# A change to a kernel

A Trainium2 kernel in Tile. Each change is traced through the code before it is run; then its result is given, and at the end why.

## The inputs

From the reference program:

~~~python
kernel_name = 'mk_conv_seq_d2_conv_nchw512_ba0c9a'
def setup_inputs(seed: int = 0):
    np.random.seed(seed)
    _w = jnp.asarray
    def _rec_inputs():
        import jax
        import jax.numpy as jnp
        _gk = jax.random.key(seed)
        x = -0.0003929 + 0.9999 * jax.random.normal(jax.random.fold_in(_gk, 1), (8, 512, 64, 64), jnp.float32)
        return x
    x = _rec_inputs()
    def _L0_conv_setup():
        import jax, jax.numpy as jnp
        import numpy as np
        B, C, H, W = (8, 512, 64, 64)
        K = 8
        def conv1x1(x, w, b):
            return jnp.einsum('bchw,oc->bohw', x, w) + b[None, :, None, None]
        def maxpool2x2(x):
            b, c, h, w = x.shape
            return x.reshape(b, c, h // 2, 2, w // 2, 2).max(axis=(3, 5))
        key = jax.random.key(seed)
        ks = jax.random.split(key, 9)
        Cqk, Cv = (C // K, C // 2)
        sc = lambda fan_in: 1.0 / np.sqrt(fan_in)
        return {'x': jax.random.normal(ks[0], (B, C, H, W), jnp.float32), 'Wf': jax.random.normal(ks[1], (Cqk, C), jnp.float32) * sc(C), 'bf': jnp.zeros((Cqk,), jnp.float32), 'Wg': jax.random.normal(ks[2], (Cqk, C), jnp.float32) * sc(C), 'bg': jnp.zeros((Cqk,), jnp.float32), 'Wh': jax.random.normal(ks[3], (Cv, C), jnp.float32) * sc(C), 'bh': jnp.zeros((Cv,), jnp.float32), 'Wv': jax.random.normal(ks[4], (C, Cv), jnp.float32) * sc(Cv), 'bv': jnp.zeros((C,), jnp.float32), 'gamma': jnp.float32(0.5)}
    _L0_conv_all = _L0_conv_setup()
    _L0_conv_in = {k: v for k, v in _L0_conv_all.items() if k in ('Wf', 'bf', 'Wg', 'bg', 'Wh', 'bh', 'Wv', 'bv', 'gamma', )}
    del _L0_conv_all
    def _L1_conv_setup():
        import jax, jax.numpy as jnp
        import numpy as np
        PARAM = 10.0
        EPS = 1e-10
        def delu(x):
            return PARAM * jax.nn.relu(x) + jnp.exp(PARAM * jnp.minimum(x, 0.0))
        key = jax.random.key(seed)
        ks = jax.random.split(key, 8)
        B, C, H, W = (8, 512, 64, 64)
        d = C // 8
        x = jax.random.normal(ks[0], (B, C, H, W), dtype=jnp.float32)
        wq = jax.random.normal(ks[1], (d, C), dtype=jnp.float32) * 0.02
        bq = jnp.zeros((d,), dtype=jnp.float32)
        wk = jax.random.normal(ks[2], (d, C), dtype=jnp.float32) * 0.02
        bk = jnp.zeros((d,), dtype=jnp.float32)
        wv = jax.random.normal(ks[3], (C, C), dtype=jnp.float32) * 0.02
        bv = jnp.zeros((C,), dtype=jnp.float32)
        gamma = jnp.zeros((1,), dtype=jnp.float32) + 0.5
        return {'x': x, 'wq': wq, 'bq': bq, 'wk': wk, 'bk': bk, 'wv': wv, 'bv': bv, 'gamma': gamma}
    _L1_conv_all = _L1_conv_setup()
    _L1_conv_in = {k: v for k, v in _L1_conv_all.items() if k in ('wq', 'bq', 'wk', 'bk', 'wv', 'bv', 'gamma', )}
    del _L1_conv_all
    return {
        "x": x,
        "L0_conv_Wf": _L0_conv_in["Wf"],
        "L0_conv_bf": _L0_conv_in["bf"],
        "L0_conv_Wg": _L0_conv_in["Wg"],
        "L0_conv_bg": _L0_conv_in["bg"],
        "L0_conv_Wh": _L0_conv_in["Wh"],
        "L0_conv_bh": _L0_conv_in["bh"],
        "L0_conv_Wv": _L0_conv_in["Wv"],
        "L0_conv_bv": _L0_conv_in["bv"],
        "L0_conv_gamma": _L0_conv_in["gamma"],
        "L1_conv_wq": _L1_conv_in["wq"],
        "L1_conv_bq": _L1_conv_in["bq"],
        "L1_conv_wk": _L1_conv_in["wk"],
        "L1_conv_bk": _L1_conv_in["bk"],
        "L1_conv_wv": _L1_conv_in["wv"],
        "L1_conv_bv": _L1_conv_in["bv"],
        "L1_conv_gamma": _L1_conv_in["gamma"],
    }
~~~

## The kernel

This version passes the check below. Parts that the changes do not touch are left out, as marked.

~~~python
from contextlib import ExitStack
import concourse.bass as bass
import concourse.tile as tile
from concourse import mybir
from concourse._compat import with_exitstack
from concourse.masks import make_identity
F32 = mybir.dt.float32
U16 = mybir.dt.uint16
AF = mybir.ActivationFunctionType
ALU = mybir.AluOpType
AX = mybir.AxisListType
PARAM = 10.0
EPS = 1e-10
P = 128
QP = 32
CH = 512
# ... lines 17 to 39 left out
):
    nc = tc.nc
    B, C, H, W = x.shape
    N = H * W
    D = WfT.shape[1]
    CV = WhT.shape[1]
    KT = C // P
    VT = CV // P
    NCHUNK = N // CH
    M = N // 4
    MT = M // P
    NT = CH // P
    TOTAL = B * NCHUNK
    HN = CH // 2
    xr = x.rearrange("b (k p) h w -> b p k (h w)", p=P)
# ... lines 55 to 70 stand in the diff
    w_kqk = const.tile([P, KT, 3 * D], F32, name="w_kqk")
    b_kq = const.tile([P, 2], F32, name="b_kq")
    b_v1 = const.tile([P, C], F32, name="b_v1")
    g1 = const.tile([P, 1], F32, name="g1")
    ident = const.tile([P, P], F32, name="ident")
    make_identity(nc, ident)
    two = const.tile([P, D], F32, name="two")
    nc.gpsimd.tensor_tensor(two, ident[:, 0:D], ident[:, D : 2 * D], ALU.add)
    ones = const.tile([P, P], F32, name="ones")
    nc.gpsimd.memset(ones, 1.0)
    kk = const.tile([P, CH], F32, name="kk")
    kb = const.tile([P, P], F32, name="kb")
    nc.gpsimd.memset(kb, 0.0)
    gb_v0 = const.tile([P, KT], F32, name="gb_v0")
    b10_kq = const.tile([P, 2], F32, name="b10_kq")
    def winograd_weights(name, a11, a12, a21, a22, shape):
        t = const.tile([P, 4] + shape, F32, name=name)
        s1, s2, s3, s4 = (t[:, i] for i in range(4))
        def form():
            nc.vector.tensor_tensor(s1, a21, a22, ALU.add)
            nc.vector.tensor_tensor(s2, s1, a11, ALU.subtract)
# ... lines 92 to 103 stand in the diff
    def load_late():
        nc.sync.dma_start(out=w_v, in_=WvT.rearrange("(k p) o -> p k o", p=P))
        nc.sync.dma_start(out=b_v0, in_=bv0.rearrange("(k p) -> p k", p=P))
        nc.sync.dma_start(out=g0, in_=gamma0.to_broadcast([P, 1]))
        nc.sync.dma_start(out=w_kqk[:, :, 0:D], in_=wkT.rearrange("(k p) o -> p k o", p=P))
        nc.sync.dma_start(out=w_kqk[:, :, D : 2 * D], in_=wqT.rearrange("(k p) o -> p k o", p=P))
        nc.sync.dma_start(out=w_kqk[:, :, 2 * D : 3 * D], in_=wkT.rearrange("(k p) o -> p k o", p=P))
        for e in range(2):
            nc.sync.dma_start(out=b_kq[e * D : (e + 1) * D, e : e + 1], in_=bk.rearrange("(p o) -> p o", o=1))
# ... lines 113 to 123 left out
    chk = const.tile([P, 2, TOTAL], F32, name="chk")
    def half(e):
        return slice(e * D, (e + 1) * D)
    def run(ctx, general):
        xa = ctx.enter_context(tc.tile_pool(name="xa", bufs=1))
# ... lines 129 to 135 stand in the diff
        temp = ctx.enter_context(tc.tile_pool(name="temp", bufs=7))
# ... lines 137 to 147 stand in the diff
        x_a, x_b = {}, {}
        def load_a(a):
            b, j = divmod(a, NCHUNK)
            if a == LEAD - 2:
                x_a[a] = xb.tile([P, KT, CH], F32, tag="xb", name=f"xa_{a}")
            elif a < LEAD - 2 and a % 3 < 2:
                if a == 0:
                    x_a["early"] = work1.tile([P, 2, KT, CH], F32, tag="E", name="x_early")
                x_a[a] = x_a["early"][:, a % 3]
            else:
                x_a[a] = xa.tile([P, KT, CH], F32, tag="xa", name=f"xa_{a}")
            if a == 0:
# ... lines 160 to 166 stand in the diff
            return TOTAL - NCHUNK <= s < TOTAL - 1
        def load_b(s):
            b, j = divmod(s, NCHUNK)
            if waits(s - 1) and s % 2:
                x_b[s] = xa.tile([P, KT, CH], F32, tag="xa", name=f"xb_{s}")
            else:
# ... lines 173 to 180 stand in the diff
            nc.vector.tensor_reduce(
                dst.rearrange("p (a b) -> p a b", b=W // 2),
                src.rearrange("p (a r b c) -> p a b r c", r=2, b=W // 2, c=2),
                AX.XY, ALU.max,
            )
        def image_of(a):
            b, j = divmod(a, NCHUNK)
            if j == 0 and b not in st:
                st[b] = {
                    "g": image.tile([P, MT // 2, P], F32, tag="g", name=f"g_{b}"),
                    "vT": image.tile([P, MT, CV], F32, tag="vT", name=f"vT_{b}"),
                    "ks": image.tile([P, NCHUNK], F32, tag="ks", name=f"ks_{b}"),
# ... lines 193 to 278 stand in the diff
            w = w.rearrange("p (h v n) -> p h v n", h=2, v=VT)
            nc.scalar.copy(w, vps[a].bitcast(U16).rearrange("p v (n h) -> p h v n", h=2))
        def turn_v(a):
            u = work1.tile([P, 2 * NT, P], U16, tag="u0", name=f"uv_{a}")[:, 0 : 2 * VT, :]
            turned_halves["v", a] = u
            nc.sync.dma_start_transpose(out=u, in_=halves["v", a])
        def join_v(a):
            b, j = divmod(a, NCHUNK)
            v = st[b]["vT"][:, j, :].bitcast(U16).rearrange("p (v c h) -> p h v c", v=VT, h=2)
            nc.scalar.copy(v, turned_halves["v", a].rearrange("p (h v) c -> p h v c", h=2))
# ... lines 289 to 294 left out
        def sums_of_v(b):
# ... lines 296 to 299 left out
            s1, s2, s3, s4 = (
                work1.tile([P, hm, P], F32, tag=f"S{i}", name=f"S{i}_{b}") for i in range(1, 5)
            )
            nc.gpsimd.tensor_tensor(s1, a21, a22, ALU.add)
            nc.gpsimd.tensor_tensor(s2, s1, a11, ALU.subtract)
            nc.gpsimd.tensor_tensor(s4, a12, s2, ALU.subtract)
            nc.gpsimd.tensor_tensor(s3, a11, a21, ALU.subtract)
# ... lines 307 to 313 stand in the diff
                es[s] = work1.tile([P, MT, CH], F32, tag="E", name=f"E_{s}")
            for e in range(2):
                nc.scalar.activation(es[s][:, 2 * i + e, :], sc[e], AF.Exp)
        def weigh_general(s, t):
            g = st[s // NCHUNK]["g"]
            sc = [bank(f"s_{s}_{t}_{e}") for e in range(2)]
            for e in range(2):
                nc.tensor.matmul(
                    sc[e], fs[s][half(e), bass.ts(t, P)], g[half(e), :, :], start=True, stop=True
# ... lines 323 to 328 left out
            if t == 0:
                es[s] = work1.tile([P, MT, CH], F32, tag="E", name=f"E_{s}")
# ... lines 331 to 338 left out
        def weigh_two(s, i):
# ... lines 340 to 352 left out
        def total(s):
# ... lines 354 to 358 left out
            for i in range(NT):
                nc.tensor.matmul(
                    pt[bass.ts(i, QP), :], ones[:, 0:QP], sums[s][:, 0, bass.ts(i, P)],
                    start=True, stop=True,
                )
        def invert(s):
            if by_quarters(s):
                rq[s] = work1.tile([P, P], F32, tag="rq", name=f"rq_{s}")
            else:
                rq[s] = rtots[s] = bank(f"rtot_{s}")
            nc.vector.reciprocal(rq[s], totals[s])
# ... lines 370 to 376 stand in the diff
            for i in range(NT):
                row = ident[:, i * QP : i * QP + 1].to_broadcast([P, P])
# ... lines 379 to 387 stand in the diff
            nc.scalar.activation(pt, rq[s], AF.Copy, accum_out=chk[:, 1, s : s + 1])
        def block(s, i, j):
            return es[s][:, bass.ts(i, MT // 2), bass.ts(j, HN)]
        def normalize_block(s, i, j):
            b = block(s, i, j)
            r = rtots[s][:, bass.ts(j, HN)].unsqueeze(1).to_broadcast([P, MT // 2, HN])
            nc.vector.tensor_tensor(b, b, r, ALU.mult)
        def sums_of_e(s, i):
            if i == 1:
                te[s] = {1: block(s, 0, 0), 2: block(s, 1, 0), 3: block(s, 1, 1)}
# ... lines 398 to 405 left out
            else:
                te[s][4] = blocks(f"T4_{s}", "T4")
                nc.vector.tensor_tensor(te[s][4], te[s][6], block(s, 1, 0), ALU.subtract)
        def attend(s, at, ts):
            v7, hm, m = st[s // NCHUNK]["v7"], MT // 2, {}
            def product(i):
                m[i] = bank(f"M{i}_{s}")[:, 0:HN]
                for k in range(hm):
                    nc.tensor.matmul(
                        m[i], v7[i][:, k, :], te[s][i][:, k, :], start=(k == 0), stop=(k == hm - 1)
                    )
# ... lines 417 to 424 stand in the diff
                m["u2"] = m["m1"][:, HN:CH]
# ... lines 426 to 433 stand in the diff
                o, u3 = os_[s], m["u3"][:, 0:HN]
                nc.vector.tensor_tensor(u3, m["u2"], m[7], ALU.add)
                nc.vector.tensor_tensor(o[:, 1, HN:CH], u3, m[5], ALU.add)
            def out_4():
                o, u3 = os_[s], m["u3"][:, 0:HN]
                nc.vector.tensor_tensor(o[:, 1, 0:HN], u3, m[4], ALU.subtract)
                nc.vector.tensor_tensor(to[s][:, 1], o[:, 1, HN:CH], to[s][:, 0], ALU.subtract)
                nc.vector.tensor_tensor(to[s][:, 2], o[:, 1, HN:CH], o[:, 0, HN:CH], ALU.subtract)
                nc.vector.tensor_tensor(to[s][:, 3], to[s][:, 1], o[:, 1, 0:HN], ALU.subtract)
            outs = {2: out_2, 6: out_6, 5: out_5, 7: out_7, 4: out_4}
# ... lines 444 to 447 left out
        def project(s, at, t, t_store):
# ... lines 449 to 451 left out
            def product(i):
                o, u = os_[s], to[s]
                b = {
                    1: o[:, 0, 0:HN], 2: o[:, 1, 0:HN], 3: o[:, 1, HN:CH],
                    4: u[:, 3], 5: u[:, 0], 6: u[:, 1], 7: u[:, 2],
                }[i]
                more = i in (6, 5, 3)
                if not more:
                    m[i] = bank(f"N{i}_{s}").rearrange("p (k n) -> p k n", k=2)
                a = m[1] if more else m[i]
                for k in range(2):
                    nc.tensor.matmul(
                        a[:, k, :], w_v7[i][:, bass.ts(k, P)], b, start=not more and k == 0,
                        stop=True, skip_group_check=more or k > 0,
                    )
# ... lines 467 to 474 left out
            def add(ij, i, op):
                nc.vector.tensor_tensor(of_x(*ij), of_x(*ij), m[i], op)
# ... lines 477 to 527 left out
            u = work1.tile([P, 2 * NT, P], U16, tag="u2", name=f"uk_{s}")
# ... lines 529 to 570 left out
        def gather(s, at, t, t_out):
            b, j = divmod(s, NCHUNK)
            G, m = st[b]["G"], {}
            def product():
                pg = m["pg"] = bank(f"pg_{s}")
                for t in range(NT):
                    nc.tensor.matmul(
                        pg[half(t % 2), :], kTs[s][:, t, :], xTs[s][:, t, :],
                        start=(t < 2), stop=(t >= NT - 2),
                    )
# ... lines 581 to 609 left out
        def turn_G_now(b, at, t):
            s = st[b]
            def product():
                pt = bank(f"pGT_{b}").rearrange("p (k d) -> p k d", d=P)[:, :, 0:D]
                for k in range(KT):
                    nc.tensor.matmul(
                        pt[:, k, :], s["G"][:, bass.ts(k, P)], two, start=True, stop=True
                    )
                gT = s["gT"] = work1.tile([P, KT, D], F32, tag="gT", name=f"gT_{b}")
                nc.scalar.mul(gT, pt, g1)
# ... lines 620 to 644 left out
        def make_KV(b, at, t, t_out):
            s = st[b]
            hc = C // 2
            def product():
                pkv = s["pkv"] = bank(f"pkv_{b}")
                for k in range(KT):
                    for h in range(2):
                        nc.tensor.matmul(
                            pkv[half(h), 0:hc], s["gT"][:, k, :], s["w_v1"][:, k, bass.ts(h, hc)],
                            start=(k == 0), stop=(k == KT - 1),
                        )
            def out():
                kv = s["kv"] = work1.tile([P, C], F32, tag="kv", name=f"kv_{b}")
                for h in range(2):
                    c = bass.ts(h, hc)
                    nc.vector.scalar_tensor_tensor(
                        kv[half(h), c], b_v1[half(h), c], s["ksum"][half(h)], s["pkv"][half(h), 0:hc],
                        ALU.mult, ALU.add,
                    )
                nc.gpsimd.tensor_copy(kv[half(1), 0:hc], kv[half(0), 0:hc])
                nc.vector.tensor_copy(kv[half(0), hc:C], kv[half(1), hc:C])
            at(t, product)
            at(t_out, out)
# ... lines 668 to 674 stand in the diff
                        qq[pair][:, bass.ts(i, P)], start=True, stop=True,
                    )
            def inversion():
                rd = work1.tile([P, P], F32, tag="rq", name=f"rq_pd_{pair}")
                nc.vector.reciprocal(rd, m["pd"])
                d = rows.tile([2 * NT, P], F32, tag="rn", name=f"rn_{pair}_row")
                nc.sync.dma_start(out=d, in_=rd[0 : P : QP // 2, :])
                rn = m["rn"] = scratch(f"rn_{pair}")
                for e in range(2):
                    row = d.rearrange("(i e) n -> e i n", e=2)[e : e + 1]
                    nc.sync.dma_start(
                        out=rn[half(e)].rearrange("p (i n) -> p i n", n=P),
                        in_=row.to_broadcast([D, NT, P]),
                    )
            def out():
                nc.vector.tensor_tensor(qq[pair], qq[pair], m["rn"], ALU.mult)
            at(t, product)
            at(t_invert, inversion)
            at(t_out, out)
        def finish(pair, ks, at, t, t_out):
            b, jp = divmod(pair, NCHUNK // 2)
            m = {}
            def product():
                kv = st[b]["kv"]
# ... lines 699 to 705 stand in the diff
                        )
                        nc.scalar.copy(y[:, i, e, :], pa)
            def out():
                nc.gpsimd.dma_start(
                    out=outr[b, :, ks[0] : ks[0] + 2, bass.ts(jp, 2 * CH)],
                    in_=m["y"].rearrange("p k e n -> p k (e n)"), accum_op=ALU.add,
                )
            at(t, product)
            if t_out is None:
                late["out"] = out
            else:
                at(t_out, out)
        def place(s, *tiles):
            b, j = divmod(s, NCHUNK)
            x_last[s] = []
            for t in tiles:
                k, n = len(x_last[s]), t.shape[1]
                nc.sync.dma_start(out=t, in_=outr[b, :, k : k + n, bass.ts(j, CH)])
# ... lines 724 to 730 stand in the diff
            ))
        def place_half(s, *tags):
            place(s, *(work1.tile([P, 2, CH], F32, tag=t, name=f"x1_{s}_{t}") for t in tags))
        def place_two(s):
            e = work1.tile([P, MT, CH], F32, tag="E", name=f"x1_{s}")
            place(s, e[:, 0:KT, :])
            place(s + 1, e[:, KT:MT, :])
        def divisors(pair):
            if "d" not in late:
                late["d"] = bank("d").rearrange("p (i t e) -> p i t e", t=NT, e=2)[:, 0 : NCHUNK // 2]
# ... lines 741 to 745 left out
        def invert_divisors(n):
            if n == 0:
                late["rd"] = small.tile([P, NCHUNK // 2, NT, 2], F32, tag="rd", name="rd")
# ... lines 749 to 761 left out
        def finish_last(pair, k):
            b, jp = divmod(pair, NCHUNK // 2)
            for e in range(2):
                pa = bank(f"pa_{pair}_{k}_{e}")
# ... lines 766 to 784 left out
        def step(s):
            here, after = 0 <= s < TOTAL, 0 <= s + 1 < TOTAL
            a = s + LEAD
            b, j = divmod(s, NCHUNK)
            b_c = b - 1
# ... lines 790 to 795 stand in the diff
                at(0.5, load_b, s)
            if TOTAL - NCHUNK <= s < TOTAL - 1:
                at(24.9, load_b, s + 1)
            if 0 <= a and a + 2 < LEAD:
                at(0.0, load_a, a + 2)
            if LEAD <= a + 1 < TOTAL:
                at(38.5, load_a, a + 1)
            if c_here and here and j == 0:
# ... lines 804 to 815 stand in the diff
            if 0 <= s - 1 < TOTAL:
                late_k = waits(s - 1)
                if late_k:
# ... lines 819 to 822 left out
                elif here:
# ... lines 824 to 842 left out
            if c_here and here and j == 0:
                at(3.6 if a < TOTAL else 0.2, start_kb, b_c)
                if a < TOTAL:
# ... lines 846 to 848 left out
                if a >= TOTAL:
                    make_KV(b_c, at, 21.4, 24.2)
            if s == TOTAL - NCHUNK:
                at(8.0, late["out"])
# ... lines 853 to 876 stand in the diff
                    at(18.7, turn_v, a - 1)
                    at(32.0, join_v, a - 1)
# ... lines 879 to 887 stand in the diff
                if here:
                    at(5.7, weigh_two, n, 0)
                    at(7.5, weigh_two, n, 2)
                    for m, t in ((2, 9.3), (4, 10.6), (6, 11.8), (8, 13.1)):
                        at(t, sum_of_e, n, m)
# ... lines 893 to 899 stand in the diff
                    t, t_invert = 19.55, 19.6
                else:
# ... lines 902 to 915 stand in the diff
                at(36.0, sums_of_e, n, 2)
            if here:
                project(s, at, 24.8, 37.6)
                if not waits(s):
                    at(35.0, features, s)
                    if s < TOTAL - 1:
# ... lines 922 to 937 left out
            first = TOTAL - NCHUNK
# ... lines 939 to 948 left out
            if s == TOTAL:
# ... lines 950 to 968 left out
                for i, p in enumerate(pairs):
# ... lines 970 to 974 left out
                    for h in range(2):
                        at(8.5 + 4 * i + 2 * h, store_last, p, h)
# ... lines 977 to 985 stand in the diff
            step(s)
    ENGINES = {
# ... lines 988 to 990 left out
    with ExitStack() as stack, tc.manual_schedule(engines=ENGINES):
        run(stack, general=False)
    least = const.tile([P, 1], F32, name="least")
    good = const.tile([P, 2 * TOTAL], F32, name="good")
    nc.vector.tensor_scalar(good, chk.rearrange("p c s -> p (c s)"), SAFE, None, ALU.is_lt)
    nc.vector.tensor_reduce(least, good, AX.X, ALU.min)
    with tc.tile_pool(name="row", bufs=1, space=bass.MemoryType.PSUM) as last:
# ... lines 998 to 1036 left out
~~~

## The check

Each version is built for the chip and then run in the instruction-level simulator with its race detector on. The run must end, and the outputs must be finite and agree with the reference within bounds. A version can fail by a data race, a semaphore race, a deadlock, NaN or inf, wrong values, a read of memory that it has not written, or a refusal by the build. The simulator fills memory that was never written with NaN and refuses most reads of bytes that still belong to an earlier tile. Tile gives a tile its slot at its first write; tiles of one tag take their slots in the order in which the code first writes them, while other ready work may be reordered; a deadlock over slots is found when the kernel is built.

## Change 1, to the kernel above

~~~diff
--- before.py
+++ after.py
@@ -55,16 +55,9 @@
     outr = out.rearrange("b (k p) h w -> b p k (h w)", p=P)
     wv1r = wvT.rearrange("(k p) o -> p k o", p=P)
     const = ctx.enter_context(tc.tile_pool(name="const", bufs=1))
-    w_fg = const.tile([P, KT, 2 * D], F32, name="w_fg")
-    nc.scalar.dma_start(out=w_fg[:, :, 0:D], in_=WfT.rearrange("(k p) o -> p k o", p=P))
-    nc.scalar.dma_start(out=w_fg[:, :, D : 2 * D], in_=WgT.rearrange("(k p) o -> p k o", p=P))
-    w_h = const.tile([P, KT, CV], F32, name="w_h")
-    nc.scalar.dma_start(out=w_h, in_=WhT.rearrange("(k p) o -> p k o", p=P))
+    w_p = const.tile([P, 20, P], F32, name="w_p")
     b_fg = const.tile([P, 1], F32, name="b_fg")
-    nc.scalar.dma_start(out=b_fg[0:D], in_=bf.rearrange("(p o) -> p o", o=1))
-    nc.scalar.dma_start(out=b_fg[D : 2 * D], in_=bg.rearrange("(p o) -> p o", o=1))
     b_h = const.tile([P, VT], F32, name="b_h")
-    nc.scalar.dma_start(out=b_h, in_=bh.rearrange("(k p) -> p k", p=P))
     w_v = const.tile([P, VT, C], F32, name="w_v")
     b_v0 = const.tile([P, KT], F32, name="b_v0")
     g0 = const.tile([P, 1], F32, name="g0")
@@ -92,12 +85,39 @@
             nc.vector.tensor_tensor(s3, a11, a21, ALU.subtract)
             nc.vector.tensor_tensor(s4, a12, s2, ALU.subtract)
         return {1: a11, 2: a12, 3: s4, 4: a22, 5: s1, 6: s2, 7: s3}, form
-    w_h7, form_w_h7 = winograd_weights(
-        "w_h7",
-        *(w_h[:, bass.ts(j, KT // 2), bass.ts(i, P)] for i in range(2) for j in range(2)),
-        [KT // 2, P],
-    )
-    form_w_h7()
+    def product_weights(w_fg, w_h, spare):
+        a = {(i, k): (w_fg if i == 0 else w_h)[:, k, (i - 1) * P * (i > 0) :][:, 0:P] for i in range(3) for k in range(KT)}
+        w = {p: w_p[:, p - 1, :] for p in range(1, 21)}
+        g, h, q, t, u = (spare[:, i, :] for i in range(5))
+        def add(out, x, y):
+            nc.vector.tensor_tensor(out, x, y, ALU.add)
+        def less(out, x, y):
+            nc.vector.tensor_tensor(out, x, y, ALU.subtract)
+        nc.scalar.copy(w[18], a[0, 3])
+        nc.scalar.copy(w[17], a[2, 1])
+        nc.scalar.copy(w[11], a[1, 3])
+        nc.scalar.mul(w[12], a[1, 1], -1.0)
+        add(h, a[0, 0], a[0, 2])
+        add(u, a[0, 1], a[0, 3])
+        add(w[8], a[1, 0], a[1, 2])
+        add(g, a[2, 0], a[2, 1])
+        less(w[20], w[8], h)
+        add(w[3], a[0, 3], w[20])
+        less(w[1], g, w[3])
+        less(w[2], w[8], g)
+        add(q, a[2, 1], a[2, 3])
+        less(w[4], w[3], q)
+        less(w[14], a[2, 2], w[2])
+        less(w[5], a[0, 2], w[2])
+        less(w[7], q, a[1, 3])
+        less(w[9], a[1, 2], a[1, 1])
+        less(w[6], w[9], a[0, 2])
+        less(t, a[1, 2], a[0, 2])
+        less(w[10], t, w[7])
+        less(w[13], a[0, 1], w[20])
+        less(w[16], a[2, 2], w[7])
+        less(w[19], a[2, 3], a[1, 3])
+        add(w[15], u, w[6])
     w_v7, form_w_v7 = winograd_weights(
         "w_v7", *(w_v[:, j, bass.ts(i, C // 2)] for i in range(2) for j in range(2)), [C // 2]
     )
@@ -129,7 +149,6 @@
         xb = ctx.enter_context(tc.tile_pool(name="xb", bufs=1))
         yc = ctx.enter_context(tc.tile_pool(name="yc", bufs=2))
         image = ctx.enter_context(tc.tile_pool(name="image", bufs=2))
-        fpool = ctx.enter_context(tc.tile_pool(name="fpool", bufs=9))
         qpool = ctx.enter_context(tc.tile_pool(name="qpool", bufs=5))
         work1 = ctx.enter_context(tc.tile_pool(name="work1", bufs=1))
         work = ctx.enter_context(tc.tile_pool(name="work", bufs=2))
@@ -137,11 +156,29 @@
         turned = ctx.enter_context(tc.tile_pool(name="turned", bufs=1))
         small = ctx.enter_context(tc.tile_pool(name="small", bufs=4))
         rows = ctx.enter_context(tc.tile_pool(name="rows", bufs=2, space=bass.MemoryType.DRAM))
-        psum = ctx.enter_context(tc.tile_pool(name="psum", bufs=8, space=bass.MemoryType.PSUM))
-        def bank(name):
-            return psum.tile([P, CH], F32, tag="m", name=name)
+        spilled = ctx.enter_context(tc.tile_pool(name="spilled", bufs=12, space=bass.MemoryType.DRAM))
+        psum = ctx.enter_context(tc.tile_pool(name="psum", bufs=1, space=bass.MemoryType.PSUM))
+        ring = {"next": 0, "wide": 0}
+        def bank(name, tag=None):
+            if tag is None:
+                tag = f"m{ring['next'] % ring['size']}"
+                ring["next"] += 1
+            return psum.tile([P, CH], F32, tag=tag, name=name)
+        def wide(name, i):
+            return bank(name, None if i < 4 or ring["size"] == 8 else f"m{i}")
         def scratch(name):
             return temp.tile([P, CH], F32, tag="t", name=name)
+        if not general:
+            w_fg = work1.tile([P, VT, CH], F32, tag="o", name="w_fg").rearrange("p v n -> p (v n)")
+            w_fg = w_fg[:, 0:CH].rearrange("p (k n) -> p k n", k=KT)
+            nc.scalar.dma_start(out=w_fg[:, :, 0:D], in_=WfT.rearrange("(k p) o -> p k o", p=P))
+            nc.scalar.dma_start(out=w_fg[:, :, D : 2 * D], in_=WgT.rearrange("(k p) o -> p k o", p=P))
+            w_h = work1.tile([P, 2, CH], F32, tag="r", name="w_h").rearrange("p i n -> p (i n)")
+            w_h = w_h.rearrange("p (k n) -> p k n", k=KT)
+            nc.scalar.dma_start(out=w_h, in_=WhT.rearrange("(k p) o -> p k o", p=P))
+            nc.scalar.dma_start(out=b_fg[0:D], in_=bf.rearrange("(p o) -> p o", o=1))
+            nc.scalar.dma_start(out=b_fg[D : 2 * D], in_=bg.rearrange("(p o) -> p o", o=1))
+            nc.scalar.dma_start(out=b_h, in_=bh.rearrange("(k p) -> p k", p=P))
         def blocks(name, tag):
             return work1.tile([P, 4, HN], F32, tag=tag, name=name)
         LEAD = NCHUNK + 1
@@ -160,7 +197,7 @@
                 for k in range(KT):
                     nc.sync.dma_start(out=x_a[a][:, k, :], in_=xr[b, :, k, bass.ts(j, CH)])
             else:
-                if a == 1:
+                if a == 1 and not general:
                     nc.gpsimd.tensor_copy(x_a[a][0:1, 0, 0:1], w_fg[0:1, 0, 2 * D - 1 : 2 * D])
                 nc.sync.dma_start(out=x_a[a], in_=xr[b, :, :, bass.ts(j, CH)])
         def waits(s):
@@ -173,8 +210,8 @@
                 x_b[s] = xb.tile([P, KT, CH], F32, tag="xb", name=f"xb_{s}")
             nc.sync.dma_start(out=x_b[s], in_=xr[b, :, :, bass.ts(j, CH)])
         st = {}
-        fgs, fs, vps = {}, {}, {}
-        th, hs, es, sums, totals, rq, rtots, te, os_, to = ({} for _ in range(10))
+        fs, vps, spills = {}, {}, {}
+        th, es, sums, totals, rq, rtots, te, os_, to = ({} for _ in range(9))
         pxs, x_last, stored, late = [], {}, {}, {}
         kTs, xTs, pks, qq, halves, turned_halves = ({} for _ in range(6))
         def pool(dst, src):
@@ -193,86 +230,145 @@
                     "G": image.tile([P, C], F32, tag="G", name=f"G_{b}"),
                 }
             return st[b]
-        def a_fg(a, at, t, t_f, t_g):
-            j = a % NCHUNK
-            def product():
-                fg = fgs[a] = bank(f"fg_{a}")
-                for k in range(KT):
-                    nc.tensor.matmul(
-                        fg, w_fg[:, k, :], x_a[a][:, k, :], start=(k == 0), stop=(k == KT - 1)
-                    )
+        B_SLOT = {
+            "v18": 0, "v14": 1, "v11": 2, "v8": 3, "v13": 4, "v19": 5,
+            "v12": 6, "v10": 7, "v21": 8, "v16": 9, "v20": 10, "v17": 11,
+        }
+        B_SUMS = (
+            ("v18", "b00", "b31", ALU.subtract), ("v14", "b00", "b01", ALU.add),
+            ("v8", "b01", "b21", ALU.subtract), ("v11", "b00", "v8", ALU.add),
+            ("v20", "b01", "b31", ALU.add), ("v20", "b11", "v20", ALU.subtract),
+            ("v17", "b00", "b10", ALU.subtract), ("v10", "b20", "v17", ALU.subtract),
+            ("v13", "b31", "v10", ALU.add), ("v19", "b30", "b31", ALU.add),
+            ("v12", "v8", "v10", ALU.subtract), ("v21", "b20", "v11", ALU.subtract),
+            ("v16", "b11", "v12", ALU.subtract), ("v17", "b30", "v17", ALU.add),
+        )
+        OPERAND = {
+            1: "b00", 2: "v11", 3: "v18", 4: "b31", 5: "v8", 6: "v12", 7: "v13", 8: "v14", 9: "v21",
+            10: "v10", 11: "v19", 12: "v16", 13: "b11", 14: "b21", 15: "b10", 16: "b20", 17: "v20",
+            18: "v17", 19: "v17", 20: "v20",
+        }
+        CHAIN = {
+            1: "A", 2: "A", 5: "A", 6: "A", 9: "A", 15: "A", 18: "A",
+            3: "B", 4: "B", 7: "B", 10: "B", 12: "B",
+            8: "C", 13: "C", 20: "C",
+            14: "E", 17: "E",
+            11: "D", 16: "D", 19: "D",
+        }
+        HEADS = {1: "m4", 3: "m5", 8: "m6", 14: "m7", 11: "m7"}
+        def parity(t, r):
+            return t.rearrange("p (y r w) -> p r y w", r=2, w=W)[:, r]
+        def a_conv(a, at, here):
+            b, j = divmod(a, NCHUNK)
+            v, slots, chains, acc = {}, {}, {}, {}
+            def rows_of(t):
+                return t.rearrange("p (y w) -> p y w", w=W)
+            def operand(name):
+                if name not in v:
+                    if name[0] == "b":
+                        v[name] = parity(x_a[a][:, int(name[1]), :], int(name[2]))
+                    else:
+                        t, i = divmod(B_SLOT[name], 2)
+                        if s_early and a % 2:
+                            t, i = B_SLOT[name] // 4, B_SLOT[name] % 4
+                            if t not in slots:
+                                slots[t] = blocks(f"v{t}_{a}", f"T{t + 1}")
+                        elif t not in slots:
+                            slots[t] = work1.tile([P, 2, HN], F32, tag=f"B{t}", name=f"v{t}_{a}")
+                        v[name] = rows_of(slots[t][:, i, :])
+                return v[name]
+            s_early = a < LEAD - 1
+            def sums(first, last):
+                for i, (to_, x, y, op) in enumerate(B_SUMS[first:last]):
+                    e = nc.vector if s_early and first == 0 else nc.gpsimd
+                    e.tensor_tensor(operand(to_), operand(x), operand(y), op)
+            def product(p):
+                c = CHAIN[p]
+                if p in HEADS:
+                    chains[c] = bank(f"{c}_{a}", HEADS[p])[:, 0:HN]
+                nc.tensor.matmul(
+                    rows_of(chains[c]), w_p[:, p - 1, :], operand(OPERAND[p]), start=p in HEADS,
+                    stop=True, skip_group_check=True,
+                )
+            def h(r, n):
+                return acc["h"][:, n, r - 1, :]
+            def into(to_, c, op):
+                nc.vector.tensor_tensor(to_, to_, chains[c], op)
+            def first_20():
+                acc["h"] = work1.tile([P, 2, VT, HN], F32, tag="h", name=f"h_{a}")
+                nc.scalar.activation(h(2, 0), chains["A"], AF.Identity, bias=b_h[:, 1:2])
+            def first_01():
+                acc["fg"] = scratch(f"fg_{a}")[:, 0:HN]
+                nc.scalar.copy(acc["fg"], chains["B"])
+            def first_11_21():
+                for r in (1, 2):
+                    nc.scalar.activation(h(r, 1), chains["C"], AF.Identity, bias=b_h[:, r - 1 : r])
+            def first_10():
+                nc.scalar.activation(h(1, 0), chains["D"], AF.Identity, bias=b_h[:, 0:1])
+            def last_01():
+                nc.vector.scalar_tensor_tensor(
+                    acc["fg"], chains["C"], b_fg, acc["fg"], ALU.add, ALU.subtract
+                )
             def out_g():
-                gp = work1.tile([P, P], F32, tag="gp", name=f"gp_{a}")
-                pool(gp[D : 2 * D, :], fgs[a][D : 2 * D, :])
-                nc.vector.tensor_scalar(
-                    image_of(a)["g"][half(j % 2), j // 2, :], gp[D : 2 * D, :], b_fg[D : 2 * D],
-                    None, ALU.add,
+                g = acc["fg"]
+                up = slice(D, 2 * D)
+                nc.vector.scalar_tensor_tensor(
+                    g[up], chains["A"][up], b_fg[up], acc["fg"][up], ALU.add, ALU.max
+                )
+                g = g.rearrange("p (n c) -> p c n", c=2)
+                nc.vector.tensor_tensor(
+                    image_of(a)["g"][half(j % 2), j // 2, :], g[up, 0], g[up, 1], ALU.max
                 )
             def out_f():
-                fg = fgs[a]
-                f = fs[a] = fpool.tile([P, CH], F32, tag="f", name=f"f_{a}")
-                for e in range(2):
-                    nc.scalar.activation(f[half(e)], fg[0:D], AF.Identity, bias=b_fg[0:D])
-            at(t, product)
-            at(t_f, out_f)
-            at(t_g, out_g)
-        def a_h(a, at, t_sums, t, t_out_3, t_pool):
-            hk = KT // 2
-            def sums_of_x():
-                b11, b12, b21, b22 = (
-                    x_a[a][:, bass.ts(i, hk), bass.ts(j, HN)] for i in range(2) for j in range(2)
-                )
-                ta, tb = blocks(f"tha_{a}", "T2"), blocks(f"thb_{a}", "T3")
-                t1, t2, t3, t4 = (u[:, bass.ts(i, hk), :] for u in (ta, tb) for i in range(2))
-                nc.gpsimd.tensor_tensor(t1, b12, b11, ALU.subtract)
-                nc.gpsimd.tensor_tensor(t2, b22, t1, ALU.subtract)
-                nc.gpsimd.tensor_tensor(t3, b22, b12, ALU.subtract)
-                nc.gpsimd.tensor_tensor(t4, t2, b21, ALU.subtract)
-                th[a] = {1: b11, 2: b21, 3: b22, 4: t4, 5: t1, 6: t2, 7: t3}
-            m = {}
-            def product(i):
-                m[i] = bank(f"H{i}_{a}")[:, 0:HN]
-                for k in range(hk):
-                    nc.tensor.matmul(
-                        m[i], w_h7[i][:, k, :], th[a][i][:, k, :], start=(k == 0), stop=(k == hk - 1)
-                    )
-            def copy_1():
-                u = m["m1"] = scratch(f"h1_{a}")
-                nc.scalar.copy(u[:, 0:HN], m[1])
-            def out_1():
-                h = hs[a] = blocks(f"h_{a}", "T4").rearrange("p (v j) n -> p v (j n)", v=VT)
-                nc.vector.tensor_tensor(h[:, 0, 0:HN], m["m1"][:, 0:HN], m[2], ALU.add)
-            def out_2():
-                h, u, w = hs[a], m["m1"], scratch(f"h2_{a}")
-                u2, u3 = u[:, HN:CH], w[:, 0:HN]
-                nc.vector.tensor_tensor(u2, u[:, 0:HN], m[6], ALU.add)
-                nc.vector.tensor_tensor(h[:, 0, HN:CH], u2, m[5], ALU.add)
-                nc.vector.tensor_tensor(h[:, 0, HN:CH], h[:, 0, HN:CH], m[3], ALU.add)
-                m["u2"], m["u3"] = u2, u3
-            def out_3():
-                h, u2, u3 = hs[a], m["u2"], m["u3"]
-                nc.vector.tensor_tensor(u3, u2, m[7], ALU.add)
-                nc.vector.tensor_tensor(h[:, 1, HN:CH], u3, m[5], ALU.add)
-                nc.vector.tensor_tensor(h[:, 1, 0:HN], u3, m[4], ALU.subtract)
+                f = acc["f"] = scratch(f"fs_{a}")
+                nc.scalar.activation(
+                    parity(f[0:D], 0), rows_of(chains["A"][0:D]), AF.Identity, bias=b_fg[0:D]
+                )
+                nc.scalar.copy(parity(f[0:D], 1), rows_of(acc["fg"][0:D]))
+                spills[a] = f
             def out_pool():
                 vp = vps[a] = work1.tile([P, VT, P], F32, tag="vp", name=f"vp_{a}")
-                for v in range(VT):
-                    pool(vp[:, v, :], hs[a][:, v, :])
-            at(t_sums, sums_of_x)
-            for i, n in ((1, 0), (2, 2), (3, 3), (6, 5), (5, 6), (7, 7), (4, 8)):
-                at(t + 0.86 * n, product, i)
-            at(t + 2.0, copy_1)
-            at(t + 4.45, out_1)
-            at(t + 6.1, out_2)
-            at(t_out_3, out_3)
-            if t_pool is None:
-                late["pool", a] = out_pool
+                m = scratch(f"hm_{a}").rearrange("p (v n) -> p v n", v=VT)
+                nc.vector.tensor_tensor(m, acc["h"][:, 0], acc["h"][:, 1], ALU.max)
+                m = m.rearrange("p v (n c) -> p c v n", c=2)
+                nc.vector.tensor_tensor(vp, m[:, 0], m[:, 1], ALU.max)
+            if s_early:
+                at(0.0, sums, 0, 4)
             else:
-                at(t_pool, out_pool)
-        def bias_v(a):
-            for v in range(VT):
-                vp = vps[a][:, v, :]
-                nc.scalar.activation(vp, vp, AF.Identity, bias=b_h[:, v : v + 1])
+                at(3.7, sums, 0, 4)
+            at(3.8, sums, 4, 14)
+            for i, (t, ps) in enumerate((
+                (17.87, (1, 3, 8)), (19.5, (2, 4, 14, 17)), (21.3, (5, 7, 11)), (28.3, (6, 10)),
+                (30.0, (9, 12, 13, 20)), (33.0, (16, 19, 15, 18)),
+            )):
+                for n, p in enumerate(ps):
+                    at(t + 0.01 * n, product, p)
+            at(18.0, first_20)
+            at(18.02, first_01)
+            at(18.04, first_11_21)
+            at(19.9, lambda: into(h(2, 1), "A", ALU.subtract))
+            at(19.91, lambda: into(h(2, 1), "B", ALU.subtract))
+            at(19.92, lambda: into(h(2, 1), "E", ALU.add))
+            at(22.6, lambda: into(acc["fg"], "A", ALU.add))
+            at(22.62, lambda: into(h(2, 0), "B", ALU.add))
+            at(23.6, first_10)
+            at(29.3, lambda: into(h(1, 1), "A", ALU.subtract))
+            at(29.32, lambda: into(h(1, 0), "B", ALU.add))
+            at(32.0, lambda: into(h(1, 0), "A", ALU.add))
+            at(32.02, lambda: into(h(1, 1), "B", ALU.subtract))
+            at(32.1, last_01)
+            at(33.5, lambda: into(h(2, 0), "D", ALU.add))
+            at(33.56, out_g)
+            at(34.2, out_f)
+            at(38.4, out_pool)
+        def store_f(a):
+            d = fs[a] = spilled.tile([D, CH], F32, tag="f", name=f"fd_{a}")
+            nc.sync.dma_start(out=d, in_=spills.pop(a)[0:D])
+        def load_f(n):
+            f = work1.tile([P, CH], F32, tag="f", name=f"f_{n}")
+            for e in range(2):
+                nc.sync.dma_start(out=f[half(e)], in_=fs[n])
+            fs[n] = f
         def split_v(a):
             w = work1.tile([P, 2, CH], U16, tag="w0", name=f"wv_{a}").rearrange("p h n -> p (h n)")
             w = halves["v", a] = w[:, 0 : 2 * CV]
@@ -307,7 +403,7 @@
             st[b]["v7"] = {1: a11, 2: a12, 3: s4, 4: a22, 5: s1, 6: s2, 7: s3}
         def weigh(s, i):
             g = st[s // NCHUNK]["g"]
-            sc = [bank(f"s_{s}_{i}_{e}") for e in range(2)]
+            sc = [wide(f"s_{s}_{i}_{e}", 2 * i + e) for e in range(2)]
             for e in range(2):
                 nc.tensor.matmul(sc[e], g[half(e), i, :], fs[s][half(e), :], start=True, stop=True)
             if i == 0:
@@ -370,7 +466,7 @@
         def spread_inverses(s):
             d = rows.tile([NT, P], F32, tag="rd", name=f"rd_{s}")
             nc.sync.dma_start(out=d, in_=rq[s][0:P:QP, :])
-            u = rtots[s] = scratch(f"rb_{s}")
+            u = rtots[s] = work1.tile([P, CH], F32, tag="rb", name=f"rb_{s}")
             nc.sync.dma_start(out=u, in_=d.rearrange("(o i) n -> o (i n)", o=1).to_broadcast([P, CH]))
         def spread_now(s):
             rtots[s] = bank(f"rtot_{s}")
@@ -379,9 +475,6 @@
                 nc.tensor.matmul(
                     rtots[s][:, bass.ts(i, P)], row, rq[s], start=True, stop=True
                 )
-        def keep_inverses(s):
-            u, rtots[s] = rtots[s], bank(f"rtot_{s}")
-            nc.scalar.copy(rtots[s], u)
         def look(s):
             pt = totals[s]
             nc.scalar.activation(pt, pt, AF.Copy, accum_out=chk[:, 0, s : s + 1])
@@ -417,8 +510,11 @@
                 if i == 1:
                     m["m1"] = scratch(f"m1_{s}")
                     nc.scalar.copy(m["m1"][:, 0:HN], m[1])
+                if i == 3:
+                    os_[s] = work1.tile([P, VT, CH], F32, tag="o", name=f"o_{s}")
+                    nc.scalar.copy(os_[s][:, 0, HN:CH], m[3])
             def out_2():
-                o = os_[s] = work1.tile([P, VT, CH], F32, tag="o", name=f"o_{s}")
+                o = os_[s]
                 nc.vector.tensor_tensor(o[:, 0, 0:HN], m["m1"][:, 0:HN], m[2], ALU.add)
             def out_6():
                 m["u3"] = scratch(f"u3_{s}")
@@ -426,8 +522,8 @@
                 nc.vector.tensor_tensor(m["u2"], m["m1"][:, 0:HN], m[6], ALU.add)
             def out_5():
                 o = os_[s]
-                nc.vector.tensor_tensor(o[:, 0, HN:CH], m["u2"], m[5], ALU.add)
-                nc.vector.tensor_tensor(o[:, 0, HN:CH], o[:, 0, HN:CH], m[3], ALU.add)
+                nc.vector.tensor_tensor(o[:, 0, HN:CH], o[:, 0, HN:CH], m["u2"], ALU.add)
+                nc.vector.tensor_tensor(o[:, 0, HN:CH], o[:, 0, HN:CH], m[5], ALU.add)
                 to[s] = blocks(f"to_{s}", "T1")
                 nc.vector.tensor_tensor(to[s][:, 0], o[:, 0, HN:CH], o[:, 0, 0:HN], ALU.subtract)
             def out_7():
@@ -668,7 +764,7 @@
         def normalize(pair, at, t, t_invert, t_out):
             m = {}
             def product():
-                pd = m["pd"] = bank(f"pd_{pair}")[:, 0:P]
+                pd = m["pd"] = bank(f"pd_{pair}", "m4")[:, 0:P]
                 for i in range(NT):
                     nc.tensor.matmul(
                         pd[bass.ts(i, QP), :], kb[:, D - QP // 2 : D + QP // 2],
@@ -699,7 +795,7 @@
                 y = m["y"] = yc.tile([P, 2, 2, CH], F32, tag="y", name=f"y_{pair}_{ks[0]}")
                 for i, k in enumerate(ks):
                     for e in range(2):
-                        pa = bank(f"pa_{pair}_{k}_{e}")
+                        pa = wide(f"pa_{pair}_{k}_{e}", 2 * k + e)
                         hf = half(1 - e)
                         nc.tensor.matmul(
                             pa, kv[hf, bass.ts(k, P)], qq[pair][hf, :], start=True, stop=True
@@ -724,7 +820,11 @@
                 stored.setdefault(s, []).append((t, k, n))
                 x_last[s] += [t[:, i, :] for i in range(n)]
         def place_first(s):
-            place(s, *(fpool.tile([P, 1, CH], F32, tag="f", name=f"x1_{s}_{k}") for k in range(KT)))
+            place(s, *(
+                work1.tile([P, 2, HN], F32, tag=f"B{k}", name=f"x1_{s}_{k}").rearrange(
+                    "p (o i) n -> p o (i n)", o=1
+                ) for k in range(KT)
+            ))
         def place_small(s, tag):
             place(s, *(
                 work1.tile([P, 1, CH], F32, tag=f"{tag}{k}", name=f"x1_{s}_{k}") for k in range(KT)
@@ -790,6 +890,7 @@
             c_here = 0 <= b_c < B
             pair = (b_c * NCHUNK + j) // 2
             work = []
+            ring["size"] = 4 if a < TOTAL else 8
             def at(t, fn, *args):
                 work.append((t, len(work), fn, args))
             if here and s <= TOTAL - NCHUNK:
@@ -804,12 +905,11 @@
                 at(0.6, load_wv1, b_c)
             if here:
                 ts = {
-                    1: (0.0, None), 2: (1.7, 3.5), 3: (3.9, None), 6: (14.4, 16.1), 5: (16.2, 20.5),
+                    1: (0.0, None), 2: (1.7, 4.0), 3: (3.9, None), 6: (14.4, 16.1), 5: (16.2, 20.5),
                     7: (17.9, 21.8), 4: (19.6, 22.5),
                 }
                 if s == 0:
                     ts.update({5: (4.0, 4.6), 6: (4.1, 4.5), 7: (4.2, 4.7), 4: (4.3, 4.8)})
-                    at(0.2, late["pool", LEAD - 1])
                 attend(s, at, ts)
                 at(-0.6, sums_of_e, s, 3)
                 at(0.3, sums_of_e, s, 4)
@@ -853,24 +953,23 @@
             if c_here and here and j == 1 and a <= TOTAL:
                 make_KV(b_c, at, 5.5, 5.55)
             if c_here and here and j == 0:
-                normalize(pair, at, 17.87 if a < TOTAL else 12.65, 22.6 if a < TOTAL else 13.7, 38.6)
+                normalize(pair, at, 16.15 if a < TOTAL else 12.65, 16.18 if a < TOTAL else 13.7, 38.6)
             if c_here and here and j % 2 == 1 and j < NCHUNK - 1:
-                normalize(pair + 1, at, 16.15 if a <= TOTAL else 12.65, 22.6 if a <= TOTAL else 13.7, 38.6)
+                normalize(pair + 1, at, 16.15 if a <= TOTAL else 12.65, 16.18 if a < TOTAL else 22.6 if a <= TOTAL else 13.7, 38.6)
             if c_here and here and j % 2 == 1:
                 cover = a == TOTAL
                 finish(pair, (0, 1), at, 21.4 if cover else 9.2, 24.9 if cover else 22.6)
                 finish(pair, (2, 3), at, 32.4 if cover else 10.9, None if cover else 22.7)
             if 0 <= a < TOTAL:
-                a_h(
-                    a, at, 19.7, 29.1, 38.2 if here else 36.9,
-                    None if s in (-2, -1) else 38.4 if here else 37.8,
-                )
-                a_fg(a, at, 21.3, 28.35 if here and j == 0 else 26.0, 29.0 if s == -1 else 24.8)
+                a_conv(a, at, here)
+                at(36.95, store_f, a)
+            if 0 <= s + 2 < TOTAL and s >= -1:
+                at(10.0, load_f, s + 2)
+            if s == -2:
+                at(20.0, load_f, 0)
             if 0 <= a - 1 < TOTAL:
                 early = a == NCHUNK
-                at(25.0 if early else 18.5, bias_v, a - 1)
                 if early:
-                    at(24.87, late["pool", a - 1])
                     at(29.2, a_turn, a - 1)
                 else:
                     at(18.6, split_v, a - 1)
@@ -879,9 +978,9 @@
                 if a % NCHUNK == 0:
                     at(29.25 if early else 39.0, sums_of_v, (a - 1) // NCHUNK)
             if s == -2:
-                at(31.2, weigh_two, 0, 0)
-                at(31.3, weigh_two, 0, 2)
-                for m, t in ((2, 33.6), (4, 33.7), (6, 35.3), (8, 35.4)):
+                at(34.3, weigh_two, 0, 0)
+                at(34.4, weigh_two, 0, 2)
+                for m, t in ((2, 34.5), (4, 34.6), (6, 35.3), (8, 35.4)):
                     at(t, sum_of_e, 0, m)
             if after:
                 n = s + 1
@@ -893,7 +992,7 @@
                 if not here:
                     t, t_invert = 24.85, 24.86
                 elif s == 0:
-                    t, t_invert = 25.7, 25.75
+                    t, t_invert = 24.75, 24.76
                 elif a == TOTAL:
                     t, t_invert = 21.2, 22.6
                 elif a > TOTAL and s % 2 == 0:
@@ -902,14 +1001,13 @@
                     t, t_invert = 16.1 if j % 2 == 1 and c_here else 17.85, 18.0
                 at(t, total, n)
                 at(t_invert, invert, n)
-                if n < 2:
-                    at(27.4 if n else 29.15, spread_now, n)
+                if n < 1:
+                    at(29.15, spread_now, n)
                 elif by_quarters(n):
-                    at(18.01, spread_inverses, n)
-                    at(23.0, keep_inverses, n)
+                    at(t_invert + 0.01, spread_inverses, n)
                 if not general:
-                    at(28.4 if t_invert > 22 else 21.5, look, n)
-                ts = {0: (29.2, 29.3, 33.5, 33.52), 1: (27.45, 27.5, 28.7, 29.2)}
+                    at(26.0 if t_invert > 22 else 21.5, look, n)
+                ts = {0: (29.2, 29.3, 33.5, 33.52), 1: (29.35, 29.4, 31.7, 31.8)}
                 for i, t in zip((1, 0, 3, 2), ts.get(n, (24.3, 26.0, 27.3, 29.2))):
                     at(t, normalize_block, n, i // 2, i % 2)
                 at(33.6, sums_of_e, n, 1)
@@ -977,9 +1075,11 @@
             for _, _, fn, args in sorted(work, key=lambda w: w[:2]):
                 fn(*args)
         if not general:
+            ring["size"] = 8
             busy = bank("busy")[:, 0:P]
             for _ in range(18):
                 nc.tensor.matmul(busy, ones, ones, start=True, stop=True)
+            product_weights(w_fg, w_h, work1.tile([P, 2, P * 4], F32, tag="T1", name="spare").rearrange("p i n -> p (i n)").rearrange("p (i n) -> p i n", n=P))
         load_a(0)
         load_a(1)
         for s in range(-LEAD, TOTAL + 1):
~~~

### Trace

**Step 1. Hunks in order.**
- Constants: `w_fg`, `w_h` and `w_h7` go; `w_p` [P, 20, P] comes.
- `product_weights` forms 20 weight blocks.
- `fpool` goes. PSUM becomes eight tags `m0..m7` with bufs=1: a ring of 4 or 8, plus fixed tags. A DRAM pool `spilled` has 12 buffers.
- Raw weights load into `o` and `r`; the `a == 1` touch is guarded by `not general`.
- `a_conv` replaces `a_fg`, `a_h` and `bias_v`, with tags B0–B5, T1–T3, `h`, `t`, `vp`.
- `store_f`/`load_f` pass f through DRAM into `f`.
- `rb` moves from `temp` to `work1`; `keep_inverses` goes.
- `attend` copies M3 out early.
- `normalize` takes `m4` and inverts earlier. `finish` and `weigh` use `wide`. `place_first` uses B tags.
- Times move in `step`; `product_weights` runs after `busy`.

**Step 2. Weight slices.** For i=0 the start is (-1)·P·0 = 0; for i=1 it is 0; for i=2 it is 128. The raw `o` view is 512 floats as [4,128] and `r` is 1024 as [4,256]. Each name in `product_weights` is formed before use: `w[20]` precedes `w[3]` and `w[13]`, and `w[9]` precedes `w[6]` and then `w[15]`. The copies read the loaded tiles, so Tile orders them after the DMAs. `spare` holds 8 blocks and five are used.

**Step 3. Does chain A give row 0, parity 0?** The products are 1, 2, 5, 6, 9, 15, 18.
- 2+5 gives w2·b00 + a02(b01−b21).
- Adding 6, 9 and 15 leaves w2·b00 + a02(b20−b00) + (a01+a03)b10.
- Product 1 adds (g−w3)b00, and g+w2−w3 = w8−w3 = a00+a02−a03.
- Product 18 has operand b30+b00−b10 and weight a03.

The total is a00·b00+a01·b10+a02·b20+a03·b30, which is exact.

**Step 4. Do the partial reads catch the right prefixes?**
- fg parity 1: `acc["fg"]` is p3 at 18.02, plus A at 22.6 (1,2,5; p6 comes at 28.3). Then C (8,13,20) + bias − acc at 32.1 gives a00·b01+a01·b11+a02·b21+a03·b31.
- h(2,1): p8−(1,2)−(3,4)+(14,17). b00 cancels because w8−g−w2=0; b01 leaves a20, b31 leaves a23.
- h(2,0): p1 at 18.0, B (3,4,7) at 22.62, D (11,16,19) at 33.5. b00 leaves g−w7+a23−a13 = a20, and b10 leaves a21.
- h(1,1): p8−(1,2,5,6)−(3,4,7,10,12) leaves a10·b01+a11·b11+a12·b21+a13·b31.
- h(1,0): p11 at 23.6, B at 29.32 (3,4,7,10; p12 is later at 30.0), A at 32.0 (1,2,5,6,9; p15 is later at 33.0). It leaves row 1.

`v17` is changed in place, but `v10` reads its first value earlier in `B_SUMS`, and products 18 and 19 come after all sums. `v20` is likewise finished before 17 and 20. The algebra holds.

**Step 5. PSUM accumulation.** Each chain starts with `start=p in HEADS`. The Trainium skill's PSUM page says a first-flag matmul clears the bits of the whole bank, so sharing would hurt. A, B and C own m4, m5 and m6. E and D share m7: E's last read is at 19.92 and D starts at 21.3 as a new tile, which waits for E's release. Reads between accumulating matmuls are ordered by Tile, and the skill allows a synchronised read in mid-group.

**Step 6. Fixed banks against other users.** Scores i=2,3 take m4–m7 at 7.5, after the preceding step's conv ended at 34.2. `finish` takes m4–m7 at 10.9. `pd` takes m4 at 16.15 and is inverted at 16.18, before A at 17.87. At s=-2 the scores come at 34.3, after `out_f` at 34.2. `if a < TOTAL` could leave pd open to 22.6 only at a=64, which is s=55, j=7; there `j < NCHUNK - 1` excludes it.

**Step 7. Ring of four.** M6 (14.4), M5 (16.2), total, M7 (17.9) and M4 (19.6) need five tags. M4 reuses M6's, read at 16.1. At s=0, M1, M2, M3, M5 fill the ring; M6 needs M1 (copied at once), M7 at 4.2 needs M2 (`out_2` at 4.0), and M4 at 4.3 needs M3, which `nc.scalar.copy(os_[s][:, 0, HN:CH], m[3])` now empties. `os_[s]` is set at 3.9, before `out_2` at 4.0. The exact times of `project`, `gather` and the last divisors are left out, so their ring lifetimes stay open.

**Step 8. f through DRAM.** `out_f` (34.2) fills both parities of rows 0–63, then `store_f` (36.95). A stored tile lives from step n−9 to n−2, at most 8 of 12. `load_f(s+2)` at 10.0 follows `weigh_two(s+1)` at 5.7 and 7.5, so the single `f` slot is free. f_0 loads at s=-2, 20.0, before 34.3. Both halves are written.

**Step 9. g and v.** `out_g` changes only rows 64–127 in place, so `out_f`'s rows 0–63 survive. Its PSUM input is one, within the VectorE rule. Bias is already in both arguments of the max. `vp` pools rows over n, then column pairs, giving [P,2,128]. It is written at 38.4, after `split_v` (18.6) or `a_turn` (29.2) read the previous one. g_7 is ready at 33.56 for weighing at 34.3.

**Step 10. Operand slots.** Early odd trips put 12 blocks in T1–T3 (4 each), and `spare` on T1 was read before. a=7 ends at 33.03 of s=-2; `sums_of_e(0,1)` comes at s=-1. Other trips use six B tags of two. `place_first` reuses them after the last conv (s=54) as [P,1,512].

**Step 11. Inverses.** `spread_now` handles n=0. Earlier n=1 also went to `spread_now`, whose form needs a quarter-shaped `rq`; `by_quarters` is not printed, but that implies the `spread_inverses` branch now serves n=1. It writes `rb` at 24.77, before 29.35. `rd` (16.18) precedes `rq` (18.0) on one tag, whose older readers ended a step before.

**Step 12. Space.** Removed: 18+2+4+4+0.5 KiB. Added: 10+12+4+2+2 KiB. The growth is about 1.5 KiB; the total cannot be formed.

**Step 13. Weighing.** No printed line breaks. The riskiest new access is reading partial chains while they still accumulate, closed by the `at` times in step 4. The residual risk is a deadlock over fixed ring tags in lines left out, then space. A pass is forecast.

Verdict before the run: it passes the check (chance of passing: 69 in 100).

### Result

The version passed the check.

## Why change 1 passed

A near version deadlocked:

~~~text
DeadlockException: Deadlock detected!
Tile A_17_3304 (needed by I-3305, InstMatmult from kernel.py::289) is waiting for a slot of tag 'm4' of pool 'psum' (bufs=1); all of that tag's slots are held by pd_0_3299.
If the tiles on a line above must be live at the same time, raise bufs= for their tag or give some of them another tag.
  line 1133, in kernel: with tile.TileContext(nc) as tc:
~~~

From that version to this one:

~~~diff
--- before.py
+++ after.py
@@ -954,7 +954,7 @@
                 make_KV(b_c, at, 5.5, 5.55)
             if c_here and here and j == 0:
-                normalize(pair, at, 17.87 if a < TOTAL else 12.65, 22.6 if a < TOTAL else 13.7, 38.6)
+                normalize(pair, at, 16.15 if a < TOTAL else 12.65, 16.18 if a < TOTAL else 13.7, 38.6)
             if c_here and here and j % 2 == 1 and j < NCHUNK - 1:
-                normalize(pair + 1, at, 16.15 if a <= TOTAL else 12.65, 22.6 if a <= TOTAL else 13.7, 38.6)
+                normalize(pair + 1, at, 16.15 if a <= TOTAL else 12.65, 16.18 if a < TOTAL else 22.6 if a <= TOTAL else 13.7, 38.6)
             if c_here and here and j % 2 == 1:
                 cover = a == TOTAL
~~~

The place that broke in the near version is tag `m4`, which has one slot (`bufs=1`). `pd` takes it through `bank(f"pd_{pair}", "m4")`, and chain A takes it through `HEADS = {1: "m4", ...}`. At s=8, where j=0 and a=17, product 1 of `a_conv` is traced at 17.87.

In the near version `pd_0` was also first written at 17.87. It goes first, because `normalize` is called before `a_conv` and `sorted(work, key=lambda w: w[:2])` keeps call order. Its only printed read, `nc.vector.reciprocal(rd, m["pd"])`, came at 22.6. That is exactly what the message names: `A_17` waits for `m4`, held by `pd_0`. The cycle likely closes on VectorE: the read of A at 19.9 is traced ahead of the reciprocal and needs A's first product.

The passing lines set 16.15 and 16.18, so `pd` is written and read before 17.87. The odd-j line, 16.15 with 22.6, spanned 17.87 too and was moved with it; its own deadlock is not run. The remaining 22.6 there would need a=64, so s=55 and j=7, which `j < NCHUNK - 1` excludes.

The deciding rule, one slot freed only after the old tile's last access, is how Tile releases a tile; the message names the holder, and the code gives the tag one slot. The near version gave no program, so nothing of it reaches a chip.

The trace in hindsight. Step 6 decided it: "`pd` takes m4 at 16.15 and is inverted at 16.18, before A at 17.87" is the ordering whose absence deadlocked the near version, and its exclusion of a=64 holds on recount. Step 13 ranked the partial chain reads as riskiest, while the near failure was over this tag, in printed lines.

The pass settles, for the build and the simulator, step 7's open ring lifetimes and step 12's unformed space total (28.5 KiB removed and 30 KiB added, recounted). Step 7 rested partly on left-out times of `project` and `gather`. Step 11 inferred the unprinted `by_quarters` for n=1.

To carry over. When a change gives several tiles one fixed single-slot PSUM tag, list each tile's first write and last access in traced order, and check that each interval ends before the next tile's first write, on every branch of the time expressions.
